# A change to a kernel

A Trainium2 kernel in raw Bass. Each change is traced through the code before it is run; then its result is given, and at the end why.

## The inputs

From the reference program:

~~~python
kernel_name = 'mk_adj_preln_d4_adj_r2_7baa1c'
~~~

The reference program's inputs, by name, type and shape:

~~~text
x: float32 [128, 64, 384]
adj: float32 [128, 64, 64]
L0_gnn_W_left: float32 [2, 384, 384]
L0_gnn_W_right: float32 [2, 384, 384]
L0_gnn_W_lin: float32 [2, 384, 384]
L0_gnn_b_lin: float32 [2, 384]
L0_gnn_ln_a: float32 [2, 384]
L0_gnn_ln_b: float32 [2, 384]
L1_gnn_Wq: float32 [384, 384]
L1_gnn_bq: float32 [384]
L1_gnn_Wk: float32 [384, 384]
L1_gnn_bk: float32 [384]
L1_gnn_Wv: float32 [384, 384]
L1_gnn_bv: float32 [384]
L1_gnn_beta: float32 []
L2_gnn_Wl: float32 [2, 384, 384]
L2_gnn_bl: float32 [2, 384]
L2_gnn_Ws: float32 [2, 384, 384]
L2_gnn_bs: float32 [2, 384]
L2_gnn_Wr: float32 [2, 384, 384]
L2_gnn_br: float32 [2, 384]
L2_gnn_ln_w: float32 [2, 384]
L2_gnn_ln_b: float32 [2, 384]
L3_gnn_Wq: float32 [384, 384]
L3_gnn_Wk: float32 [384, 384]
L3_gnn_Wv: float32 [384, 384]
L3_gnn_bv: float32 [384]
L3_gnn_Wo: float32 [384, 384]
L3_gnn_bo: float32 [384]
~~~

## The kernel

This version passes the check below. Parts that the changes do not touch are left out, as marked.

~~~python
import itertools
from contextlib import ExitStack
import numpy as np
import concourse.bass as bass
from concourse import mybir
F32 = mybir.dt.float32
F32R = mybir.dt.float32r
ALU = mybir.AluOpType
ACT = mybir.ActivationFunctionType
AX = mybir.AxisListType
P = 128
S = 64
H = 384
C = H // P
B = 128
T = 4
GT = T * P
NG = B * S // GT
# ... lines 19 to 22 left out
LOOP = NG // 2 - 1
# ... lines 24 to 32 left out
K_ID, K_SIDE, K_TRI = range(3)
PHASES = [
    dict(kind="gnn", mats=(0, 1, 2), wT=2, wN=1, rows=(V_L0B0,), cols=(), norm=None, first=True, second=False),
    dict(kind="gnn", mats=(3, 4, 5), wT=2, wN=1, rows=(V_L0B1, V_L0A1, V_L0N1), cols=(V_L0A0, V_L0N0), norm=True,
         first=False, second=True),
    dict(kind="att1", mats=(7, 6, 8), wT=2, wN=1, rows=(V_BV,), cols=(V_BK, V_BQ), norm=None, first=False,
         second=False),
    dict(kind="gcn", mats=(9, 10, 11), wT=0, wN=3, rows=(V_BL0, V_BS0, V_BR0), cols=(), norm=None, first=True,
         second=False),
    dict(kind="gcn", mats=(12, 13, 14), wT=0, wN=3, rows=(V_BL1, V_BS1, V_BR1, V_G1, V_N1), cols=(V_G0, V_N0),
         norm=True, first=False, second=True),
    dict(kind="att3", mats=(16, 15, 17, 18), wT=2, wN=1, rows=(V_BV3, V_BO3), cols=(), norm=None, first=False,
# ... lines 45 to 47 left out
class Group:
# ... lines 49 to 56 left out
    def index(self):
# ... lines 58 to 61 left out
class Steps:
    def __init__(self, sem):
        self.sem, self.per, self.base = sem, 4, LEAD
    def at(self, g, k):
        return g.turn * (2 * self.per) + (g.p * self.per + k + 1 + self.base)
    def next_phase(self):
        self.base += NG * self.per
class Loads:
    def __init__(self, sems):
        self.sems, self.base, self.used = sems, 1, True
    def sem(self, g):
        return self.sems[g.par]
    def at(self, g):
# ... lines 75 to 83 stand in the diff
        def sb(name, shape, dt=F32):
            return ctx.enter_context(nc.sbuf_tensor(name, shape, dt))
        def sem(name):
            return ctx.enter_context(nc.semaphore(name))
        mask = sb("mask", [P, 3, P])
# ... lines 89 to 95 left out
        z_sb = sb("z_sb", [P, T, H])
        def f32r(first, *shape):
            view = fast[:, first:first + int(np.prod(shape))]
            names = "abcde"[:len(shape)]
            return view.rearrange(f"p ({' '.join(names)}) -> p {' '.join(names)}", **dict(zip(names, shape)))
# ... lines 101 to 106 left out
        adjc = sb("adjc", [P, 2, T, S])
        biasc = sb("biasc", [P, 2, T, S])
# ... lines 109 to 111 left out
        ve = sb("ve", [P, T])
        rstd = sb("rstd", [P, T])
# ... lines 114 to 117 left out
        psum = ctx.enter_context(nc.psum_tensor("psum", [P, 8, 512], F32))
        pp = [psum[:, b, :] for b in (0, 1)]
        s_bank, tp, ob = psum[:, 2:6, 0:C * S], psum[:, 6, 0:H], psum[:, 7, :]
        at = [0]
        def take(*shape):
            n = int(np.prod(shape))
            view = room[:, at[0]:at[0] + n]
            at[0] += n
            assert at[0] <= ROOM, at[0]
            names = "abcde"[:len(shape)]
            if len(shape) == 1:
                return view
            return view.rearrange(f"p ({' '.join(names)}) -> p {' '.join(names)}",
                                  **dict(zip(names, shape)))
        q_T = take(2, C, GT)
        k_T = take(2, C, GT)
        s_sb = take(2, HEADS, S)
        p_T = take(PAIRS, P)
        o_n = take(2, H)
        mx = take(2, HEADS)
        am = take(2, HEADS)
        sums = take(2, HEADS)
        rinv = take(2, HEADS)
        at[0] = 0
        h_full = take(2, C, GT)
        n_T = take(C, T, 2, 2, S)
        lin = take(2, T, H + 1)
# ... lines 145 to 151 stand in the diff
        at[0] = 2 * C * GT
        lin3 = take(2, 3, T, H)
        d_x2 = take(2, T, P)
        es, dm, dj = take(T, S), take(T, S), take(T, S)
        c4 = take(T, H)
        y4c = take(T, H)
        bstat4c, bmv4c = take(T, 6), take(T, 2)
        nmax4 = take(T)
        nms4, esum4, dsum4, diag4 = (take(2, T) for _ in range(4))
        rden4c, rsq4, vv4, scl4c, nscl4c = (take(T) for _ in range(5))
        names = ("bn ag ve rstd nb z relu hi lo pp evac_t evac_n s stt mxr absr sub ex sm ri n0 tp pt av o "
                 "olo y xr xb bm bm2 aup alt t1 t2 t3 um nm dd dg dT dT2 cx cc bs ba rp rr vv sq dn rc nbb z1 m1 m2 m3 th mu").split()
        st = {n: Steps(sem(f"{n}_done")) for n in names}
        ld = {n: Loads([sem(f"{n}_even"), sem(f"{n}_odd")]) for n in "x_in z_in adj_in adj_in2 stored".split()}
# ... lines 166 to 169 left out
        blocks_set = sem("blocks_set")
        init_done = sem("init_done")
        A = {n: s.at for n, s in st.items()}
        def done(ins, name):
            return ins.then_inc(st[name].sem, 1)
        def after(eng, name, g, k):
            eng.wait_ge(st[name].sem, A[name](g, k))
        def settle(eng):
            eng.sem_inc(settled, 1)
        def n_parts(ph):
            return ph["wT"] * C + ph["wN"] * T
        def set_per(ph):
            kind = ph["kind"]
            used = "th hi lo pp evac_n s ex tp " + {
                "gnn": "relu evac_t aup mu t3 dT cx bs ba rp sq dn rc nbb z1 ",
                "gcn": "relu um nm dd dg sm ri dT cx cc bs ba rp rr vv sq nbb z1 ",
                "att1": "evac_t stt mxr sub ri pt av o xr bm bm2 ",
                "att3": "evac_t stt mxr absr sub sm rc ri n0 pt av o olo y xb xr ",
            }[kind]
# ... lines 189 to 195 stand in the diff
                    1 if name in whole.split() else T
            ld["z_in"].used = bool(ph["norm"])
            ld["adj_in2"].used = kind == "gnn"
            st["pp"].per = n_parts(ph)
            st["evac_n"].per = ph["wN"] * T
# ... lines 201 to 207 stand in the diff
            for s in (*st.values(), *ld.values()):
                s.next_phase()
        def reset():
            for s in st.values():
                s.base = LEAD
# ... lines 213 to 220 left out
        def enter(eng, n):
            if n and not PHASES[n]["second"]:
                result = st[result_of(PHASES[n - 1])]
                eng.wait_ge(result.sem, result.base)
        def result_of(ph):
            return "z1" if ph["first"] else "xr"
# ... lines 227 to 232 left out
        def bank_of(G, slot):
            return pp[(G.p + 1 + slot) % 2]
        T_SLOT, N_SLOT, H_SLOT = (0, 1, 2, 3, 4, 5), (6, 10, 11, 12), (7, 8, 9)
# ... lines 236 to 241 left out
        G_SLOT, GH_SLOT = (0, 1, 2, 3, 4, 5, 6, 7, 11, 12, 13, 14), (8, 9, 10)
# ... lines 243 to 248 left out
        def _(sp):
            sp.wait_ge(boot, 1)
            sp.dma_start(x_ring[:, 0], x_view[0][0]).then_inc(ld["x_in"].sem(Group(0, 0)), 16)
            sp.dma_start(mask[:], masks.rearrange("m p f -> p m f")).then_inc(mask_in, 16)
            sp.dma_start(beta_sb[:], beta.to_broadcast([P, 1])).then_inc(mask_in, 16)
            for n, ph in phases():
# ... lines 255 to 257 left out
                enter(sp, n)
                def load_x(src, g, index):
                    sp.wait_ge(ld["stored"].sem(g), ld["stored"].at(g + -4))
                    sp.dma_start(x_ring[:, bass.ds(g.slot, 1)].rearrange("p a t f -> p (a t) f"),
                                 src[bass.ds(index, 1)].rearrange("a p t f -> p (a t) f")).then_inc(
                                     ld["x_in"].sem(g), 16)
                def load_z(g, index):
                    after(sp, "th", g + -1, C - 1)
# ... lines 266 to 272 stand in the diff
                            "a p t q -> p (a t) q")).then_inc(ld["adj_in2"].sem(g), 16)
                def load_w(n, m):
                    first = w_total(n - 1) + m
                    if first:
                        sp.wait_ge(w_split, 2 * first)
                    sp.dma_start(w_raw[:], w_view[PHASES[n]["mats"][m]]).then_inc(w_in, 16)
                if n == 0:
# ... lines 280 to 283 left out
                    for i, r in enumerate(COLS):
                        sp.dma_start(cols_all[:, i], v_cols[r]).then_inc(col_in, 16)
                sp.wait_ge(init_done, 1)
                if ph["second"]:
                    after(sp, "evac_n", Group(0, -1), st["evac_n"].per - 1)
                for i, r in enumerate(ph["rows"]):
                    sp.dma_start(rows[:, i], v_all[r:r + 1, :].to_broadcast([P, H])).then_inc(par_in, 16)
# ... lines 291 to 297 left out
                for g in (2, 3):
                    g_ = Group(0, g)
                    sp.wait_ge(ld["x_in"].sem(g_), ld["x_in"].at(g_ + -2))
                    load_x(xs, g_, g)
                def body(g, one, two):
                    if from_z and two:
                        load_z(g + 2, (g + 2).index)
                    after(sp, result_of(ph), g, T - 1)
                    dst = zs if ph["first"] else xd
                    sp.dma_start(dst[bass.ds(g.index, 1)].rearrange("a p t f -> p (a t) f"),
                                 x_ring[:, bass.ds(g.slot, 1)].rearrange("p a t f -> p (a t) f")).then_inc(
                                     ld["stored"].sem(g), 16)
                    if two:
                        load_adj(ph, g + 2, (g + 2).index)
                with sp.Fori(0, LOOP - 1) as turn:
                    for p in (0, 1):
                        g = Group(turn, p)
                        body(g, True, True)
                        load_x(xs, g + 4, (g + 4).index)
# ... lines 317 to 332 left out
            for par in (0, 1):
                sp.wait_ge(ld["stored"].sems[par], 16 * ld["stored"].base)
        @block.gpsimd
        def _(pool):
            for s in st.values():
# ... lines 338 to 344 left out
            for n, ph in phases():
                kind = ph["kind"]
                pool.wait_ge(mask_in, 32)
                def norm_root(g):
                    after(pool, "ve", g, 0)
                    after(pool, "z", g, -1)
                    done(nc.gpsimd.tensor_tensor(rstd[:], ve[:], halfs[:, 1], ALU.pow), "rstd")
# ... lines 352 to 355 left out
                if kind == "att1":
                    nc.gpsimd.memset(v_x[:], 0.0).then_inc(v_set, 1)
                    pool.wait_ge(v_set, 1)
                    for e in (0, 1):
                        nc.gpsimd.memset(v_x[e * S:(e + 1) * S, :, :, :, 2 * HD + e:2 * HD + e + 1],
                                         1.0).then_inc(v_set, 1)
                    pool.wait_ge(v_set, 3)
# ... lines 363 to 376 stand in the diff
                        done(nc.gpsimd.tensor_tensor(sides[:, :, 1], adjc[:, g.par],
# ... lines 378 to 393 stand in the diff
                        done(nc.gpsimd.tensor_tensor(root4, bmv4[:, :, 1], halfs[:, 0], ALU.pow), "sq")
                    def affine(g, t):
                        after(pool, "z1", g, t)
                        done(nc.gpsimd.tensor_tensor(y4[:, t], y4[:, t], rows[:, 1], ALU.mult), "m1")
                        after(pool, "m1", g, t)
                        done(nc.gpsimd.tensor_tensor(y4[:, t], y4[:, t], rows[:, 2], ALU.add), "m2")
                    def body(g, one, two):
# ... lines 401 to 408 left out
                        if one:
                            keep_d(g + 1, turned=two)
# ... lines 411 to 415 left out
                elif kind.startswith("att"):
                    def shift(g, t):
                        b = t % 2
                        after(pool, "mxr", g, t)
                        if kind == "att3":
# ... lines 421 to 424 left out
                    def weigh(g, t):
                        b = t % 2
                        if kind == "att3":
                            after(pool, "ri", g, t)
                            done(nc.gpsimd.tensor_tensor(s_sb[:, b], s_sb[:, b],
                                                         rinv[:, b].unsqueeze(2).to_broadcast([P, HEADS, S]),
                                                         ALU.mult), "n0")
                    def add_to_x(g, t):
                        x_t = x_ring[:, bass.ds(g.slot, 1), t].rearrange("p a f -> p (a f)")
                        if t == 0:
                            pool.wait_ge(ld["x_in"].sem(g), ld["x_in"].at(g))
                            after(pool, "z", g, T - 1)
                        if kind == "att1":
                            after(pool, "o", g, t)
                            settle(pool)
                            done(nc.gpsimd.tensor_tensor(x_t, x_t, o_n[:, t % 2], ALU.add), "xr")
                        else:
                            settle(pool)
# ... lines 443 to 460 left out
                    shift(Group(0, 0), 0)
                    shift(Group(0, 0), 1)
                    pool.wait_ge(par_in, par_total(n))
                    weigh(Group(0, 0), 0)
                else:
                    if ph["first"]:
                        nc.gpsimd.memset(d_x2[:], 0.0).then_inc(blocks_set, 1)
                        pool.wait_ge(blocks_set, 3)
                    def attend(G):
                        pool.wait_ge(ld["adj_in"].sem(G), ld["adj_in"].at(G))
                        after(pool, "ex", G, T - 1)
                        after(pool, "tp", G + -1, 0)
                        after(pool, "sm", G + -1, 0)
                        done(nc.gpsimd.tensor_tensor(dm, es, adjc[:, G.par], ALU.mult), "dd")
                        after(pool, "dd", G, 0)
                        after(pool, "ri", G + -1, 0)
                        eye = mask[:, K_TRI, S:2 * S].unsqueeze(1).to_broadcast([P, T, S])
                        done(nc.gpsimd.tensor_tensor(dj, dm, eye, ALU.mult), "dg")
                    def sigma_of(g):
                        after(pool, "vv", g, 0)
                        after(pool, "nbb", g + -1, 0)
                        after(pool, "z1", g + -1, T - 1)
                        done(nc.gpsimd.tensor_tensor(scl4c, vv4, halfs[:, 1], ALU.pow), "sq")
                    def affine(g, t):
                        after(pool, "z1", g, t)
                        done(nc.gpsimd.tensor_tensor(y4c[:, t], y4c[:, t], rows[:, 3], ALU.mult), "m1")
# ... lines 487 to 503 left out
        def _(pe):
            pe.wait_ge(boot, 1)
            pe.wait_ge(mask_in, 32)
            ident = mask[:, K_ID]
            for n, ph in phases():
                kind = ph["kind"]
                nT, nP = ph["wT"] * C, n_parts(ph)
                if kind == "gnn":
                    def turn_next(g, first=False):
# ... lines 513 to 516 left out
                        for c in range(C):
                            if c == 2:
                                after(pe, "relu", g, 0)
                            elif first:
                                if n:
                                    after(pe, "evac_n", g, -1)
                            elif c == 0:
# ... lines 524 to 532 stand in the diff
                            after(pe, "lo", G, C - 1)
                        if j < 2:
                            if first:
                                after(pe, "relu", G, 2 - j)
                            else:
                                after(pe, "evac_n", G + -1, 2 + j)
                        elif j <= 2 * C:
                            after(pe, "evac_t", G, j - 2)
                        elif j == 2 * C + 3:
                            after(pe, "evac_n", G, 1)
                        elif turned:
                            after(pe, "relu", G + 1, j - 2 * C)
                        elif j == 2 * C + 1:
                            after(pe, "evac_n", G, 0)
                        else:
                            after(pe, "evac_t", G, 2 * C - 1)
                        dst = bank_of(G, slot_of(j))
                        k = 0
                        for c in range(C):
                            for wpart, hpart in ((w_hi, h_hi2), (w_hi, h_lo2), (w_lo, h_hi2)):
                                if j < 2 * C:
                                    m, oc = divmod(j, C)
                                    mm = nc.tensor.matmul(dst, wpart[m][:, c, oc * P:(oc + 1) * P], hpart[G.par][:, c],
                                                          start=(k == 0), stop=(k == 3 * C - 1))
                                else:
                                    t = j - 2 * C
                                    mm = nc.tensor.matmul(dst[:, 0:H], hpart[G.par][:, c, t * P:(t + 1) * P],
                                                          wpart[2][:, c, :], start=(k == 0), stop=(k == 3 * C - 1))
                                k += 1
                        done(mm, "pp")
                    def score(G):
                        after(pe, "evac_t", G, 2 * C - 1)
                        after(pe, "mu", G + -1, 0)
                        for t in range(T):
                            for c in range(C):
                                for a in (0, 1):
                                    mm = nc.tensor.matmul(
                                        psum[a * S:(a + 1) * S, 2, t * P:(t + 1) * P],
# ... lines 571 to 588 stand in the diff
                            score(g + 1)
                            if two:
                                turn_next(g + 2)
                            for j in range(2 * C + 1, nP):
                                part(g + 1, j, turned=two)
# ... lines 594 to 600 stand in the diff
                    score(Group(0, 0))
                    turn_next(Group(0, 1))
                    for j in range(2 * C + 1, nP):
                        part(Group(0, 0), j)
                    sweep(pe, body)
                    continue
                if kind.startswith("att"):
                    third = kind == "att3"
                    part_slot, h_slot = (A3_SLOT, A3H_SLOT) if third else (A1_SLOT, A1H_SLOT)
                    def turn_next(g, c, first=False):
                        if c == 0:
                            after(pe, "z", g, T - 1)
                        if first:
                            if c < 2:
                                after(pe, "evac_n", g, -1)
# ... lines 616 to 619 left out
                        elif third:
                            after(pe, *(("evac_n", g + -1, 0), ("lo", g, 1))[c - 1])
                        else:
                            after(pe, "lo", g, c - 1)
                        dst = pp[c % 2] if first else bank_of(g + 1, h_slot[c])
                        for t in range(T):
                            mm = nc.tensor.transpose(dst[:, t * P:(t + 1) * P], z_sb[:, t, c * P:(c + 1) * P], ident)
                        done(mm, "th")
                    def part(G, j, first=False, turned=True):
                        if j == 0:
                            after(pe, "lo", G, C - 1)
                            if not first:
                                after(pe, "evac_n", G + -1, T - 1 if third else T - 2)
                        elif j == 1:
# ... lines 634 to 637 left out
                            else:
                                after(pe, "evac_n", G + -1, T - 1)
                        elif not third:
# ... lines 641 to 644 left out
                            elif j < 9:
                                after(pe, "evac_n", G, j - 7)
                            elif turned:
# ... lines 648 to 664 left out
                        else:
                            after(pe, "evac_n", G, j - 7)
                        dst = bank_of(G, part_slot[j])
                        k = 0
                        for c in range(C):
                            for wpart, hpart in ((w_hi, h_hi2), (w_hi, h_lo2), (w_lo, h_hi2)):
                                if j < 2 * C:
                                    m, oc = divmod(j, C)
                                    mm = nc.tensor.matmul(dst, wpart[m][:, c, oc * P:(oc + 1) * P], hpart[G.par][:, c],
                                                          start=(k == 0), stop=(k == 3 * C - 1))
                                else:
                                    t = j - 2 * C
                                    mm = nc.tensor.matmul(dst[:, 0:H], hpart[G.par][:, c, t * P:(t + 1) * P],
                                                          wpart[2][:, c, :], start=(k == 0), stop=(k == 3 * C - 1))
                                k += 1
                        done(mm, "pp")
                    def score(g, t):
# ... lines 682 to 684 left out
                        for c in range(C):
                            for a in (0, 1):
                                own = slice(t * P + a * S, t * P + (a + 1) * S)
                                for j in range(HC):
                                    r = slice(j * HD, (j + 1) * HD)
                                    mm = nc.tensor.matmul(psum[a * S:(a + 1) * S, 2 + j, c * S:(c + 1) * S],
                                                          q_T[r, g.par, c, own], k_T[r, g.par, c, own],
                                                          start=True, stop=True, skip_group_check=True)
                        done(mm, "s")
                    def turn_p(g, t, half):
# ... lines 695 to 697 left out
                        for i in range(3):
                            u = 2 * (3 * half + i)
                            mm = nc.tensor.transpose(tp[:, i * P:(i + 1) * P],
                                                     s_sb[:, t % 2, u:u + 2].rearrange("p h k -> p (h k)"), ident)
                        done(mm, "tp")
                    def mix(g, t):
                        after(pe, "pt", g, 2 * t + 1)
                        after(pe, "evac_n", g, t)
                        after(pe, "olo" if third else "o", g, t - 1)
                        if third:
                            for c, a, v in itertools.product(range(C), (0, 1), (0, 1)):
                                w = 2 * c + v
                                mm = nc.tensor.matmul(
                                    ob[v * S:(v + 1) * S, c * P + a * S:c * P + (a + 1) * S],
                                    v_x[:, t, a, w, 0:2 * HD], p_T[:, w, a * S:(a + 1) * S],
                                    start=True, stop=True, skip_group_check=True)
                        else:
                            width = 2 * HD + 2
                            for w in range(PAIRS):
                                for a in (0, 1):
                                    own = slice(a * S, (a + 1) * S)
                                    mm = nc.tensor.matmul(ob[own, w * width:(w + 1) * width], p_T[:, w, own],
                                                          v_x[:, t, a, w], start=True, stop=True,
                                                          skip_group_check=True)
                        done(mm, "av")
                    def out(g, t, one, two):
# ... lines 724 to 736 left out
                        for c in range(C):
                            for wpart, opart in ((w_hi, o_hi), (w_hi, o_lo), (w_lo, o_hi)):
                                mm = nc.tensor.matmul(dst[:, 0:H], opart[:, b, c * P:(c + 1) * P],
# ... lines 740 to 808 left out
                else:
                    def turn_next(g, first=False):
# ... lines 811 to 814 left out
                        for c in range(C):
                            if c == 2:
                                after(pe, "relu", g, 0)
                            elif not first:
                                after(pe, "evac_n", g + -1, 6 + c)
                            elif n:
                                after(pe, "evac_n", g, -1)
                            for t in range(T):
                                mm = nc.tensor.transpose(bank_of(g + 1, GH_SLOT[c])[:, t * P:(t + 1) * P],
                                                         z_sb[:, t, c * P:(c + 1) * P], ident)
                            done(mm, "th")
                    def part(G, j, first=False, turned=True):
                        if j == 0:
                            after(pe, "lo", G, C - 1)
                        if j < 2:
                            if first:
                                after(pe, "relu", G, 1 + j)
                            else:
                                after(pe, "evac_n", G + -1, 10 + j)
                        elif j < 8 or j >= 10:
                            after(pe, "evac_n", G, j - 2)
                        elif turned:
                            after(pe, "relu", G + 1, j - 7)
                        else:
                            after(pe, "evac_n", G, 15 - j)
                        dst = bank_of(G, G_SLOT[j])
                        m, t = divmod(j, T)
                        k = 0
                        for c in range(C):
                            for wpart, hpart in ((w_hi, h_hi2), (w_hi, h_lo2), (w_lo, h_hi2)):
                                mm = nc.tensor.matmul(dst[:, 0:H], hpart[G.par][:, c, t * P:(t + 1) * P],
                                                      wpart[m][:, c, :], start=(k == 0), stop=(k == 3 * C - 1))
                                k += 1
                        done(mm, "pp")
                    def score(G):
                        after(pe, "relu", G, C - 1)
                        after(pe, "ex", G + -1, T - 1)
                        for t in range(T):
                            for c in range(C):
                                for a in (0, 1):
                                    hh = h_full[:, G.par, c, t * P + a * S:t * P + (a + 1) * S]
                                    mm = nc.tensor.matmul(psum[a * S:(a + 1) * S, 2, t * S:(t + 1) * S], hh, hh,
                                                          start=(c == 0), stop=(c == C - 1))
                        done(mm, "s")
                    def turn_d(G):
                        after(pe, "dd", G, 0)
                        after(pe, "dT", G + -1, T - 1)
                        for t in range(T):
                            for a in (0, 1):
                                mm = nc.tensor.matmul(psum[a * S:(a + 1) * S, 3, t * S:(t + 1) * S], dm[:, t],
                                                      ident[:, a * S:(a + 1) * S], start=True, stop=True)
                        done(mm, "tp")
                    def mix(g, t):
                        if t == 0:
                            after(pe, "dT", g, T - 1)
                        after(pe, "evac_n", g, 2 * T + t)
                        after(pe, "cc", g + -1, t)
                        nc.tensor.matmul(psum[:, 4 + t, 0:H], d_x2[:, 0, t], lin3[:, g.par, 0, t], start=True, stop=False)
                        done(nc.tensor.matmul(psum[:, 4 + t, 0:H], d_x2[:, 1, t], lin3[:, g.par, 2, t], start=False,
                                              stop=True), "cx")
                    def body(g, one, two):
                        if one:
                            part(g + 1, 0)
                        for t in range(T):
                            mix(g, t)
                        if one:
# ... lines 881 to 887 left out
                            if two:
                                turn_next(g + 2)
                            for j in range(8, nP):
                                part(g + 1, j, turned=two)
                    turn_next(Group(0, 0), first=True)
                    enter(pe, n)
                    if ph["first"]:
                        pe.wait_ge(blocks_set, 3)
                    score(Group(0, 0))
                    for j in range(8):
                        pe.wait_ge(w_split, 2 * (w_total(n - 1) + j // T + 1))
                        part(Group(0, 0), j, first=True)
                    turn_d(Group(0, 0))
                    turn_next(Group(0, 1))
                    pe.wait_ge(w_split, 2 * w_total(n))
# ... lines 903 to 907 left out
        def _(act):
            act.wait_ge(boot, 1)
            for n, ph in phases():
                kind = ph["kind"]
                att = kind.startswith("att")
                if ph["cols"]:
                    act.wait_ge(col_in, 16 * len(COLS))
                cols = cols_all[:, COLS.index(ph["cols"][0]):] if ph["cols"] else None
                def normed(g, t):
                    if ph["norm"]:
                        return
                    if t == 0:
                        after(act, "nb", g, 0)
                        after(act, "th", g + -1, C - 1)
                    settle(act)
                    done(nc.scalar.activation(z_sb[:, t], x_ring[:, bass.ds(g.slot, 1), t].rearrange(
                        "p a f -> p (a f)"), ACT.Identity, bias=negb[:, t:t + 1], scale=rstd[:, t:t + 1]), "z")
                def activate(g, c):
                    after(act, "th", g, c)
                    dst = h_full[:, g.par, c]
                    src = bank_of(g + 1, (H_SLOT if kind == "gnn" else GH_SLOT)[c])
# ... lines 929 to 934 left out
                if att:
                    third = kind == "att3"
                    def top_h(g, c, first=False):
                        after(act, "th", g, c)
                        src = pp[c % 2] if first else bank_of(g + 1, (A3H_SLOT if third else A1H_SLOT)[c])
                        done(nc.scalar.activation(h_hi2[g.par][:, c], src, ACT.Relu), "hi")
                    def keep_t(G, j):
# ... lines 942 to 944 left out
                        src = bank_of(G, (A3_SLOT if third else A1_SLOT)[j])
# ... lines 946 to 950 left out
                    def exps(g, t):
                        after(act, "sub", g, t)
                        done(nc.scalar.activation(s_sb[:, t % 2], s_sb[:, t % 2], ACT.Exp), "ex")
# ... lines 954 to 963 left out
                    def body(g, one, two):
                        def turned(*js):
# ... lines 966 to 977 left out
                        turned(0)
                        keep_p(g, 0, 1)
                        turned(1)
                        keep_o(g, 0)
                        norms(0)
                        turned(2)
                        keep_p(g, 1, 0)
                        exps(g, 2)
                        turned(3)
                        keep_p(g, 1, 1)
                        norms(1, 2)
                        turned(4)
                        keep_o(g, 1)
                        norms(3)
                        turned(5)
# ... lines 993 to 1018 left out
                elif kind == "gnn":
                    def keep_n(G, j):
                        after(act, "pp", G, j)
                        side, c = divmod(j, C)
                        done(nc.scalar.activation(n_T[:, c, :, :, side].rearrange("p t a k -> p (t a) k"),
                                                  bank_of(G, slot_of(j)).rearrange("p (b k) -> p b k", k=S),
# ... lines 1025 to 1031 stand in the diff
                        if ph["first"]:
                            dst = x_ring[:, bass.ds(g.slot, 1), t].rearrange("p a f -> p (a f)")
                            settle(act)
                        else:
                            after(act, "xr", g + -1, t)
                            dst = y4[:, t]
                        done(nc.scalar.activation(dst, psum[:, 4 + t, 0:H], ACT.Identity, bias=nscl4[:, t:t + 1],
                                                  scale=scl4[:, t:t + 1]), "z1")
# ... lines 1040 to 1076 left out
                else:
                    def exps(G, t):
                        if t == 0:
                            after(act, "um", G, 0)
                            after(act, "dd", G + -1, 0)
                            after(act, "rp", G + -2, 0)
                        done(nc.scalar.activation(es[:, t], psum[:, 2, t * S:(t + 1) * S], ACT.Exp, scale=1.0 / TEMPER,
                                                  bias=nms4[:, G.par, t:t + 1], accum_out=esum4[:, G.par, t:t + 1]), "ex")
                    def scaled(g, t):
                        after(act, "nbb", g, 0)
                        if ph["first"]:
                            dst = x_ring[:, bass.ds(g.slot, 1), t].rearrange("p a f -> p (a f)")
                            settle(act)
# ... lines 1090 to 1092 left out
                        done(nc.scalar.activation(dst, c4[:, t], ACT.Identity, bias=nscl4c[:, t:t + 1],
                                                  scale=scl4c[:, t:t + 1]), "z1")
# ... lines 1095 to 1119 left out
        def _(dve):
            dve.wait_ge(boot, 1)
            dve.wait_ge(mask_in, 32)
            for n, ph in phases():
                kind = ph["kind"]
                att = kind.startswith("att")
                def stats_of(g, *halves):
                    if ph["norm"]:
                        return
                    for half in halves:
                        if half == 0:
                            dve.wait_ge(ld["x_in"].sem(g), ld["x_in"].at(g))
# ... lines 1132 to 1144 left out
                            done(nc.vector.tensor_scalar(ve[:], mv[:, :, 1], LN_EPS, None, ALU.add), "ve")
# ... lines 1146 to 1169 left out
                    done(nc.vector.tensor_tensor(dst, src, rows[:, m], ALU.add), "evac_n")
# ... lines 1171 to 1185 left out
                if att:
# ... lines 1187 to 1236 left out
                    def sums_of(g, t):
                        b = t % 2
                        if third:
# ... lines 1240 to 1244 left out
                            done(nc.vector.scalar_tensor_tensor(out=rinv[:, b], in0=am[:, b], scalar=0.0,
                                                                in1=sums[:, b], op0=ALU.is_gt, op1=ALU.mult), "ri")
                    def keep_o(g, t):
# ... lines 1248 to 1252 left out
                        else:
# ... lines 1254 to 1259 left out
                            done(nc.vector.tensor_tensor(
                                heads(o_n[:, b]), mixed[:, :, 0:2 * HD].rearrange("p i (e d) -> p i e d", d=HD),
                                rinv[:, b].rearrange("p (i e) -> p i e", e=2).unsqueeze(3).to_broadcast(
                                    [P, PAIRS, 2, HD]), ALU.mult), "o")
                    def add_x(g, t):
                        if not third:
                            return
                        x_t = x_ring[:, bass.ds(g.slot, 1), t].rearrange("p a f -> p (a f)")
                        after(dve, "xb", g, t)
                        after(dve, "y", g, t)
                        src = bank_of(g + 1, Y_SLOT[t])[:, 0:H]
# ... lines 1271 to 1333 left out
                    soft_a(Group(0, 0), 0)
                    soft_a(Group(0, 0), 1)
                    sums_of(Group(0, 0), 0)
                    sweep(dve, body)
                    continue
# ... lines 1339 to 1345 stand in the diff
                        after(dve, "bs", g, T - 1)
                        after(dve, "nbb", g + -1, 0)
                        after(dve, "sq", g + -1, 0)
                        settle(dve)
                        for t in range(T):
                            done(nc.vector.bn_aggr(bmv4[:, t], bstat4[:, t]), "ba")
                        after(dve, "dn", g + -1, 0)
                        done(nc.vector.tensor_scalar(rden4, psum[:, 4:8, H], 1e-10, 1e-3, ALU.add, ALU.mult), "rp")
                    def scale_of(g):
                        after(dve, "sq", g, 0)
                        after(dve, "rp", g, 0)
                        after(dve, "rc", g + -1, 0)
                        done(nc.vector.scalar_tensor_tensor(out=den4, in0=root4, scalar=UNBIAS, in1=rden4, op0=ALU.mult,
                                                            op1=ALU.add), "dn")
                        after(dve, "dn", g, 0)
                        after(dve, "z1", g + -1, T - 1)
                        done(nc.vector.reciprocal(scl4, den4), "rc")
                        after(dve, "rc", g, 0)
                        done(nc.vector.scalar_tensor_tensor(out=nscl4, in0=bmv4[:, :, 0], scalar=-1.0, in1=scl4,
                                                            op0=ALU.mult, op1=ALU.mult), "nbb")
                    def scores_of(G):
                        after(dve, "s", G, 0)
                        after(dve, "aup", G, 1)
                        after(dve, "t3", G + -1, 0)
                        done(nc.vector.tensor_tensor(v_sb.rearrange("p t s k -> p (t s k)"), psum[:, 2, :],
                                                     sides.rearrange("p t s k -> p (t s k)"), ALU.mult), "mu")
                        after(dve, "mu", G, 0)
                        after(dve, "ex", G + -1, 0)
                        done(nc.vector.tensor_tensor(ut, v_sb[:, :, 0], v_sb[:, :, 1], ALU.add), "t3")
                    def add_x(g, t):
                        x_t = x_ring[:, bass.ds(g.slot, 1), t].rearrange("p a f -> p (a f)")
                        if t == 0:
                            dve.wait_ge(ld["x_in"].sem(g), ld["x_in"].at(g))
                        after(dve, "m2", g, t)
                        settle(dve)
# ... lines 1381 to 1433 left out
                else:
                    def gather(g, t):
                        after(dve, "cx", g, t)
                        after(dve, "z1", g + -1, t)
# ... lines 1438 to 1481 left out
                    def keep_d(G, side):
                        after(dve, "tp", G, 0)
                        half = (mask[:, K_TRI, 0:S], mask[:, K_SIDE, S:2 * S])[side]
                        for a in (0, 1):
                            r = slice(a * S, (a + 1) * S)
                            done(nc.vector.tensor_tensor(
                                d_x2[r, side, :, r], psum[r, 3, 0:T * S].rearrange("p (t k) -> p t k", k=S),
                                half[r].unsqueeze(1).to_broadcast([S, T, S]), ALU.mult), "dT")
                    def add_x(g, t):
                        x_t = x_ring[:, bass.ds(g.slot, 1), t].rearrange("p a f -> p (a f)")
                        if t == 0:
                            dve.wait_ge(ld["x_in"].sem(g), ld["x_in"].at(g))
                        after(dve, "m2", g, t)
                        settle(dve)
                        done(nc.vector.scalar_tensor_tensor(out=x_t, in0=y4c[:, t], scalar=0.0, in1=x_t, op0=ALU.max,
                                                            op1=ALU.add), "xr")
                    def body(g, one, two):
# ... lines 1499 to 1502 left out
                        def turned(c):
# ... lines 1504 to 1537 left out
                        turned(0)
                        nat(8)
                        added(1)
                        turned(1)
                        nat(9)
                        added(2)
                        turned(2)
# ... lines 1545 to 1576 left out
    m[K_TRI] = np.concatenate([k < q, k == q], axis=1)
    return m
def kernel(**inputs):
    import numpy as _np
    import concourse.bacc as _bacc
# ... lines 1582 to 1587 stand in the diff
    by_pair = _np.arange(H).reshape(PAIRS, 2, HD).transpose(1, 0, 2).reshape(-1)
    mats += [a["L1_gnn_Wq"], a["L1_gnn_Wk"], a["L1_gnn_Wv"][:, by_pair]]
    for l in (0, 1):
        mats += [a["L2_gnn_Wl"][l].T, a["L2_gnn_Ws"][l].T, a["L2_gnn_Wr"][l].T]
    mats += [a["L3_gnn_Wq"].T, a["L3_gnn_Wk"].T, a["L3_gnn_Wv"].T[:, by_pair], a["L3_gnn_Wo"].T]
    vecs = []
    for name in ("L0_gnn_b_lin", "L0_gnn_ln_a", "L0_gnn_ln_b"):
        vecs += [a[name][0], a[name][1]]
    vecs += [a["L1_gnn_bq"], a["L1_gnn_bk"], a["L1_gnn_bv"][by_pair]]
    for name in ("L2_gnn_bl", "L2_gnn_bs", "L2_gnn_br", "L2_gnn_ln_w", "L2_gnn_ln_b"):
        vecs += [a[name][0], a[name][1]]
    vecs += [a["L3_gnn_bv"][by_pair], a["L3_gnn_bo"]]
# ... lines 1600 to 1606 stand in the diff
        "beta": _np.ascontiguousarray(a["L1_gnn_beta"].reshape(1, 1)),
        "masks": _masks(),
    }
    nc = _bacc.Bacc("TRN2", target_bir_lowering=False, num_devices=1)
    args = [nc.dram_tensor(k, v.shape, _mybir.dt.from_np(v.dtype), kind="ExternalInput").ap()
            for k, v in arrays.items()]
    args += [nc.dram_tensor(k, (B * S, H), _mybir.dt.float32, kind="Internal").ap() for k in ("x_mid", "z_mid")]
    args.append(nc.dram_tensor("out_0", (B * S, H), _mybir.dt.float32, kind="ExternalOutput").ap())
    graph_layers(nc, *args)
    r = _run(nc, [arrays], core_ids=[0])
    return r.results[0]["out_0"].reshape(B, S, H)
~~~

## The check

Each version is built for the chip and then run in the instruction-level simulator with its race detector on. The run must end, and the outputs must be finite and agree with the reference within bounds. A version can fail by a data race, a semaphore race, a deadlock, NaN or inf, wrong values, a read of memory that it has not written, or a refusal by the build. The simulator fills memory that was never written with NaN and refuses most reads of bytes that still belong to an earlier tile. The race detector takes semaphore waits and drains, with what follows from them, as order. Queue order serves between TensorE's matmuls and transposes, except in the row-tile case below; on another engine it does not order a compute instruction's write after an earlier compute instruction's read, whatever the distance. It also counts as data races, when nothing orders them, two engines on one PSUM bank and 32-partition quadrant, reads included; two matmuls from different row tiles of one tiling mode into one bank and quadrant; and two Pool instructions in which different Q7 cores both read or both write the same 16 partitions, the cores being counted from each operand's start partition. A wait on an engine's compute instruction covers its earlier compute instructions. Most reads of SBUF or PSUM bytes last written under another tensor's name are refused, padding included.

## Change 1, to the kernel above

~~~diff
--- before.py
+++ after.py
@@ -75,9 +75,10 @@
         return g.turn * 16 + 16 * (g.p // 2 + 1 + self.base)
     def next_phase(self):
         self.base += NG // 2 if self.used else 0
-def graph_layers(nc, x_in, adj, adj_t, w_all, v_all, v_cols, beta, masks, x_mid, z_mid, out):
+def graph_layers(nc, x_in, adj, adj_q, adj_t, w_all, v_all, v_cols, beta, masks, x_mid, z_mid, out):
     x_view = [t.rearrange("(g t p) f -> g p t f", p=P, t=T) for t in (x_in, x_mid, z_mid, out)]
     adjc_view = adj.rearrange("(g t a) q k -> g (a q) t k", t=T, a=2)
+    adjq_view = adj_q.rearrange("(g t a) q k -> g (a q) t k", t=T, a=2)
     adjt_view = adj_t.rearrange("(g t a) k q -> g (a k) t q", t=T, a=2)
     w_view = w_all.rearrange("m (c p) o -> m p c o", p=P)
     with ExitStack() as ctx:
@@ -145,7 +146,7 @@
         sides = take(T, 2, S)
         v_sb = take(T, 2, S)
         ut, et = take(T, S), take(T, S)
-        d_x = take(T, P)
+        d_k = take(T, S)
         y4 = take(T, H)
         bstat4, bmv4 = take(T, 6), take(T, 2)
         root4, rden4, den4, scl4, nscl4 = (take(T) for _ in range(5))
@@ -189,7 +190,7 @@
             used += "" if ph["norm"] else "bn ag ve rstd nb z "
             used += "m1 m2 xr " if ph["second"] else ""
             used = [name for name in used.split() if kind != "gnn" or name != "tp"]
-            whole = "ve rstd nb bm bm2 " + {"gnn": "s mu t3 ex rp sq dn rc nbb",
+            whole = "ve rstd nb bm bm2 " + {"gnn": "s mu t3 ex dT rp sq dn rc nbb",
                                             "gcn": "s nm um dd dg sm ri tp rp rr vv sq nbb"}.get(kind, "")
             for name, s in st.items():
                 s.per = 0 if name not in used else C if name in ("relu", "hi", "lo", "th") else \
@@ -201,7 +202,7 @@
             if ph["wT"]:
                 st["evac_t"].per = ph["wT"] * C
             if kind == "gnn":
-                st["aup"].per = st["dT"].per = 2
+                st["aup"].per = st["cx"].per = 2
             if kind.startswith("att"):
                 st["tp"].per = st["pt"].per = 2 * T
         def end_phase():
@@ -266,7 +267,8 @@
                     sp.dma_start(z_sb[:], zs[bass.ds(index, 1)].rearrange("a p t f -> p (a t) f")).then_inc(
                         ld["z_in"].sem(g), 16)
                 def load_adj(ph, g, index):
-                    sp.dma_start(adjc[:, g.par], adjc_view[bass.ds(index, 1)].rearrange(
+                    view = adjq_view if ph["kind"] == "gnn" else adjc_view
+                    sp.dma_start(adjc[:, g.par], view[bass.ds(index, 1)].rearrange(
                         "a p t k -> p (a t) k")).then_inc(ld["adj_in"].sem(g), 16)
                     if ph["kind"] == "gnn":
                         sp.dma_start(biasc[:, g.par], adjt_view[bass.ds(index, 1)].rearrange(
@@ -363,14 +365,13 @@
                 enter(pool, n)
                 if kind == "gnn":
                     if ph["first"]:
-                        nc.gpsimd.memset(d_x[:], 0.0).then_inc(blocks_set, 1)
                         nc.gpsimd.memset(lin[:, :, :, H:H + 1], 1.0).then_inc(blocks_set, 1)
-                        pool.wait_ge(blocks_set, 2)
+                        pool.wait_ge(blocks_set, 1)
                     def sides_of(g):
                         pool.wait_ge(ld["adj_in"].sem(g), ld["adj_in"].at(g))
                         pool.wait_ge(ld["adj_in2"].sem(g), ld["adj_in2"].at(g))
                         after(pool, "mu", g + -1, 0)
-                        after(pool, "dT", g + -1, 1)
+                        after(pool, "dT", g + -1, 0)
                         side = mask[:, K_SIDE].rearrange("p (s k) -> p s k", k=S)
                         done(nc.gpsimd.tensor_tensor(sides[:, :, 0], biasc[:, g.par],
                                                      side[:, 0].unsqueeze(1).to_broadcast([P, T, S]), ALU.mult), "aup")
@@ -378,16 +379,14 @@
                                                      side[:, 1].unsqueeze(1).to_broadcast([P, T, S]), ALU.mult), "aup")
                     def keep_d(g, turned=True):
                         after(pool, "ex", g, 0)
-                        after(pool, "cx", g + -1, T - 1)
+                        after(pool, "cx", g + -1, 1)
                         after(pool, "aup", g, 1)
                         after(pool, "sq", g + -1, 0)
                         if ph["second"]:
                             after(pool, "m2", g + -1, T - 1)
                         else:
                             after(pool, "rstd", g + (1 if turned else 0), 0)
-                        for a in (0, 1):
-                            r = slice(a * S, (a + 1) * S)
-                            done(nc.gpsimd.tensor_tensor(d_x[r, :, r], et[r], biasc[r, g.par], ALU.mult), "dT")
+                        done(nc.gpsimd.tensor_tensor(d_k, et, biasc[:, g.par], ALU.mult), "dT")
                     def sigma_of(g):
                         after(pool, "ba", g, T - 1)
                         after(pool, "dn", g + -1, 0)
@@ -524,9 +523,9 @@
                                 after(pe, "evac_t", g + -1, 2 * C - 1)
                             else:
                                 after(pe, "evac_n", g + -1, 0)
+                            turned = bank_of(g + 1, H_SLOT[c]).rearrange("p (i a b k) -> p i b a k", i=2, a=2, b=2)
                             for t in range(T):
-                                mm = nc.tensor.transpose(bank_of(g + 1, H_SLOT[c])[:, t * P:(t + 1) * P],
-                                                         z_sb[:, t, c * P:(c + 1) * P], ident)
+                                mm = nc.tensor.transpose(turned[:, t // 2, t % 2], z_sb[:, t, c * P:(c + 1) * P], ident)
                             done(mm, "th")
                     def part(G, j, first=False, turned=True):
                         if j == 0:
@@ -571,18 +570,23 @@
                                         h_full[:, G.par, c, t * P + a * S:t * P + (a + 1) * S],
                                         n_T[:, c, t, a].rearrange("p s k -> p (s k)"), start=(c == 0), stop=(c == C - 1))
                         done(mm, "s")
-                    def mix(g, t):
-                        if t == 0:
-                            after(pe, "dT", g, 1)
-                        after(pe, "evac_n", g, t)
-                        after(pe, "z1", g + -1, t)
-                        done(nc.tensor.matmul(psum[:, 4 + t, 0:H + 1], d_x[:, t], lin[:, g.par, t], start=True, stop=True),
-                             "cx")
+                    def mix(g, pair):
+                        if pair == 0:
+                            after(pe, "dT", g, 0)
+                        after(pe, "evac_n", g, 2 * pair + 1)
+                        after(pe, "z1", g + -1, 2 * pair + 1)
+                        settle(pe)
+                        for a in (0, 1):
+                            for b in (0, 1):
+                                r, i = slice(b * S, (b + 1) * S), 2 * pair + a
+                                mm = nc.tensor.matmul(psum[a * S:(a + 1) * S, 4 + 2 * pair + b, 0:H + 1], d_k[r, i],
+                                                      lin[r, g.par, i], start=True, stop=True, skip_group_check=True)
+                        done(mm, "cx")
                     def body(g, one, two):
                         if one:
                             part(g + 1, 0)
-                        for t in range(T):
-                            mix(g, t)
+                        mix(g, 0)
+                        mix(g, 1)
                         if one:
                             for j in range(1, 2 * C + 1):
                                 part(g + 1, j)
@@ -594,7 +598,7 @@
                     turn_next(Group(0, 0), first=True)
                     enter(pe, n)
                     if ph["first"]:
-                        pe.wait_ge(blocks_set, 2)
+                        pe.wait_ge(blocks_set, 1)
                     for j in range(2 * C + 1):
                         pe.wait_ge(w_split, 2 * (w_total(n - 1) + min(j // C, 2) + 1))
                         part(Group(0, 0), j, first=True)
@@ -1025,7 +1029,7 @@
                                                   ACT.Identity), "evac_t")
                     def exps(G):
                         after(act, "t3", G, 0)
-                        after(act, "dT", G + -1, 1)
+                        after(act, "dT", G + -1, 0)
                         done(nc.scalar.activation(et, ut, ACT.Exp, scale=1.0 / TEMPER), "ex")
                     def scaled(g, t):
                         after(act, "nbb", g, 0)
@@ -1339,7 +1343,7 @@
                 elif kind == "gnn":
                     def context(g):
                         for t in range(T):
-                            after(dve, "cx", g, t)
+                            after(dve, "cx", g, t // 2)
                             if t == 0:
                                 after(dve, "ba", g + -1, T - 1)
                             done(nc.vector.bn_stats(bstat4[:, t], psum[:, 4 + t, 0:H]), "bs")
@@ -1582,6 +1586,7 @@
     from concourse import mybir as _mybir
     from concourse.bass_utils import run_bass_kernel_spmd as _run
     a = {k: _np.asarray(v) for k, v in inputs.items()}
+    by_half = a["adj"].reshape(NG * 2, 2, 2, S, S).transpose(0, 2, 1, 3, 4).reshape(B, S, S)
     mats = []
     for l in (0, 1):
         mats += [a["L0_gnn_W_left"][l], a["L0_gnn_W_right"][l], a["L0_gnn_W_lin"][l].T]
@@ -1600,7 +1605,8 @@
     arrays = {
         "x_in": _np.ascontiguousarray(a["x"].reshape(B * S, H)),
         "adj": _np.ascontiguousarray(a["adj"]),
-        "adj_t": _np.ascontiguousarray(a["adj"].transpose(0, 2, 1)),
+        "adj_q": _np.ascontiguousarray(by_half),
+        "adj_t": _np.ascontiguousarray(by_half.transpose(0, 2, 1)),
         "w_all": _np.ascontiguousarray(_np.stack(mats)),
         "v_all": _np.ascontiguousarray(_np.stack(vecs)),
         "v_cols": _np.ascontiguousarray(_np.stack(vecs).reshape(-1, C, P).transpose(0, 2, 1)),
~~~

### Trace

1. The diff in order:
   - Signature: new DRAM input `adj_q`, viewed as `adjq_view`.
   - Room: `d_x` (T, P) becomes `d_k` (T, S), so `y4` and the gnn views after it, up to the next reset of `at[0]`, move down 256 floats.
   - `set_per`: in gnn `dT` has per 1 and `cx` has per 2.
   - `load_adj`: gnn fills `adjc` from `adjq_view`.
   - Pool setup: the `d_x` memset goes, and gnn's `blocks_set` wait is 1.
   - `sides_of` and `keep_d`: one full-partition `dT`; wait indices change.
   - PE `turn_next`: transposes write a permuted bank view.
   - PE `mix`: per pair, four matmuls with K=64 and M=64 into banks 4 to 7, plus `settle(pe)`.
   - PE setup waits `blocks_set` 1.
   - ACT `exps` waits `dT` 0; DVE `context` waits `cx` `t // 2`.
   - Host: `by_half` feeds `adj_q` and `adj_t`.

2. Does the permutation agree with itself? `turned` maps "(i a b k) -> p i b a k" and is indexed `[t // 2, t % 2]`. Tile t=1 with half a=1 goes to i=0, b=1, a=1, column 128+64=192: position tile 1, upper half. In general graph (tile 2i+b, half a) sits at position tile 2i+a, half b. On the host NG=16, so the reshape is (32, 2, 2, 64, 64), and swapping axes 1 and 2 puts graph (b, a) at (a, b). That is the same map, and `adj_t` uses it too. The whole bank of 512 columns is written over four t, so the later Relu reads no unwritten column.

3. Does `mix` undo the permutation? For pair 0, a=1, b=0 it takes `d_k[0:64, 1]` and `lin[0:64, par, 1]`, which is graph (tile 0, half 1). The output is partitions 64..127 of bank 4, the natural place for tile 0, half 1. For pair 1, a=0, b=1 it takes rows 64..127 of position 2, graph (tile 3, half 0), and writes partitions 0..63 of bank 7. Rows of `et` and `biasc` are k and columns are q, so `lhsT.T @ rhs` gives q rows. The values agree.

4. Do two row tiles meet in one bank? Row tile 0 (b=0) writes banks 4 and 6; row tile 1 writes 5 and 7. The two values of a write different quadrants. The Trainium skill's PSUM page makes a collision a matter of bank × quadrant and names different row tiles as unsafe there; the `+ b` in the bank index keeps them apart. Each region has one `start=True` matmul and no accumulation, so cleared bits in another quadrant do not matter. The moving width is 385, within 512.

5. Are the new counts right?
   - `cx`: two `mix` calls give 2 increments, per 2. `context` waits `cx` 0 for t=0,1 (banks 4, 5) and 1 for t=2,3 (banks 6, 7).
   - The TensorE page says matmuls complete in program order, so one increment on the fourth matmul covers the four.
   - `dT`: one increment, per 1; all printed gnn waits use index 0.
   - gcn recomputes per: `dT` is T=4, from two sides times two halves, and `cx` is 4.

6. Can `mix` overwrite banks that are still read? `mix(g, 0)` waits `z1` (g-1, 1), after ACT has read banks 4 and 5. `rp` of g-1 reads column H of all four banks, but it comes before `dn`, `rc`, `nbb` and therefore before `z1`. Pair 1 waits `z1` (g-1, 3). For `lin`, pair 0 waits `evac_n` (g, 1) and pair 1 waits (g, 3), the last of their two positions. These orders hold.

7. Is `d_k` written before it is read, and kept until then? `keep_d` writes all of [P, T, S], and PE waits `dT` (g, 0). The next write waits `cx` (g-1, 1), the last `mix` of that group. No block of zeros is used any more, so the removed memset leaves no unwritten bytes. Pool now takes full 128-partition operands starting at 0, so no core's slice shifts. The room use of the gnn views shrinks.

8. Is `settle(pe)` harmful? It only increments `settled`, as on ACT, DVE and Pool, and no printed line waits on that semaphore. Its declaration is in left-out lines. The strided transpose output is fp32, so the paired 2-byte rule of the PSUM page does not apply; whether the builder accepts the three-dimensional output cannot be decided from the printed lines.

9. Which waits went with the removed memset? It carried `.then_inc(blocks_set, 1)`. The printed increments before the change are gnn first: `d_x` 1, `lin` 1, total 2, matching `pool.wait_ge(blocks_set, 2)` and the PE wait of 2. Later, at phase 3 (gcn, first), `nc.gpsimd.memset(d_x2[:], 0.0).then_inc(blocks_set, 1)` brings it to 3, matching `pool.wait_ge(blocks_set, 3)`.

10. What is the total now? Phase 0 adds 1 from the `lin` memset. Phase 1 is gnn but `first=False`: 0. Phase 2 is att1: its memsets increment `v_set`, not `blocks_set`. Phase 3 adds 1: total 2. The unchanged lines `pool.wait_ge(blocks_set, 3)` and, on PE, `pe.wait_ge(blocks_set, 3)` ask for 3. The only later `first=True` phase would be none: phase 4 has `first=False`. Could a left-out line supply one? A hidden increment before phase 0 would have let the old wait of 2 pass before the second memset, and the old exact totals 2 and 3 leave no place for it.

11. What follows at run time? Pool issues the `d_x2` memset in phase 3, the semaphore reaches 2, and Pool stops. PE reaches its own wait for 3 before `score(Group(0, 0))` and stops. Then no `s`, `ex` or `dd` is produced, ACT and DVE wait in turn, and no schedule frees them.

12. Weighing: the layout, the banks, the gnn counts and the reuse of `d_k` hold up in phases 0 and 1. The certain fault is the `blocks_set` total of 2 against a wait of 3 in the first gcn phase, met on every schedule. The run is forecast to hang there.

Verdict before the run: it deadlocks (chance of passing: 4 in 100).

### Result

The version deadlocked.

~~~text
DeadlockException: Deadlock detected!
simulate(): machine quiescent with 5 timeline(s) still parked — deadlock:
  The program has branches, so an instruction said to be still to come may never run.
  Core 0: PL is stuck at I-1528 (EventSemaphore, just before kernel.py:473): blocks_set (Sem177) is 2 and must be >= 3. Everything found on this core that adds to it has run; PL I-1524 (Memset, kernel.py:466) is the last in program order.
  Core 0: PE is stuck at I-4958 (EventSemaphore, just before kernel.py:860): blocks_set (Sem177) is 2 and must be >= 3. Everything found on this core that adds to it has run; PL I-1524 (Memset, kernel.py:466) is the last in program order.
  Core 0: ACT is stuck at I-9294 (EventSemaphore, just before kernel.py:1087): um_done (Sem136) is 32 and must be >= 33. DVE I-11768 (TensorScalarPtr, kernel.py:1478) would add 1, but comes 3 instructions after I-11764, where DVE is stuck; 7 more instructions would add to it.
  Core 0: DVE is stuck at I-11764 (EventSemaphore, just before kernel.py:1474): s_done (Sem112) is 128 and must be >= 129. PE I-4982 (Matmult, kernel.py:860) would add 1, but comes 24 instructions after I-4958, where PE is stuck; 23 more instructions would add to it.
  Core 0: SP is stuck at I-13914 (FusedRegOps, just before kernel.py:309): z1_done (Sem153) is 160 and must be >= 164. ACT I-9349 (Activation, kernel.py:1097) would add 1, but comes 28 instructions after I-9294, where ACT is stuck; 31 more instructions would add to it.
~~~

## Trying a fix

Steps 9 to 11 found this: `blocks_set` is 2, PL at I-1528 and PE at I-4958 need 3, and I-1524, the `d_x2` memset, is its last increment. A repair must lower both gcn waits to 2; an extra increment would signal no block.

~~~diff
--- before.py
+++ after.py
@@ -465,5 +465,5 @@
                     if ph["first"]:
                         nc.gpsimd.memset(d_x2[:], 0.0).then_inc(blocks_set, 1)
-                        pool.wait_ge(blocks_set, 3)
+                        pool.wait_ge(blocks_set, 2)
                     def attend(G):
                         pool.wait_ge(ld["adj_in"].sem(G), ld["adj_in"].at(G))
@@ -897,5 +897,5 @@
                     enter(pe, n)
                     if ph["first"]:
-                        pe.wait_ge(blocks_set, 3)
+                        pe.wait_ge(blocks_set, 2)
                     score(Group(0, 0))
                     for j in range(8):
~~~

The `lin` memset supplies 1 and the `d_x2` memset supplies 2, so both gcn waits now end exactly when `d_x2` is zeroed. The printed gnn waits of 1 already match. gcn and att3 did not complete in the failing run, so a hidden fault there, or wrong values from the permuted layout, is the remaining risk. The gcn counts of `dT` and `cx` agree with their printed increments, which makes a pass likely. Chance of passing: 88 in 100.

The patched version passed the check.

The run confirms that lowering both gcn waits to 2 cures the hang and that no second fault of the later phases shows in the check; the patched version was not run on a chip. Pool and PE still start behind the zeroed `d_x2`, so no order is lost and the change is kept whole. Neither hunk was tested alone. Each of the two memsets adds 1, which makes the 2. Lowering the waits was not the only possible repair: one more increment that runs without depending on the gcn waits would also have made 3 reachable. The printed lines show no other `blocks_set` wait to mend.

## Why change 1 failed

A wait needs a count that the program can reach; the rule comes from the code and the message. Before the change, the `d_x` memset supplied the increment that made the gcn waits reachable. A chip would hang as well, since no instruction supplies the third increment; the Trainium skill's page on debugging hangs lists unsatisfiable semaphore waits as a cause (not run).

The trace in hindsight. The forecast before the first run was right. Steps 9 and 10 decided it, and step 11 correctly names the two engines that stop at `blocks_set`; the message confirms that ACT and DVE follow, and adds SP.

Step 8 left open whether the builder accepts the strided transpose output, and noted that the declaration of `settled` stands in left-out lines. The patched version keeps `settle(pe)`, the permuted transpose output and the row-tiled `mix`, so its pass settles those doubts for the build and the simulator only.

To carry over. When a change deletes an instruction that increments a semaphore, recount every later wait on that semaphore up to its next reset, if it has one, on every engine, including waits in other phases that the change does not touch.
